# A change to a kernel

A Trainium2 kernel in Tile. Each change is traced through the code before it is run; then its result is given, and at the end why.

## The inputs

From the reference program:

~~~python
kernel_name = 'mk_perceiver_d1_seqx_r2_6fbb17'
~~~

The reference program's inputs, by name, type and shape:

~~~text
x: float32 [4, 128, 512]
ctx_1024: float32 [4, 2048, 512]
L0_xattn_w_proj: float32 [512, 512]
L0_xattn_b_proj: float32 [512]
L0_attn_norm_w: float32 [512]
L0_attn_W_in: float32 [512, 192]
L0_attn_b_in: float32 [192]
L0_attn_W_x: float32 [64, 64]
L0_attn_b_x: float32 [64]
L0_attn_W_dt: float32 [64, 64]
L0_attn_b_dt: float32 [64]
L0_attn_W_out: float32 [64, 512]
L0_attn_b_out: float32 [512]
L0_ffn_gate_w: float32 [8, 512]
L0_ffn_gate_bias: float32 [8]
L0_ffn_w1: float32 [8, 512, 512]
L0_ffn_w3: float32 [8, 512, 512]
L0_ffn_w2: float32 [8, 512, 512]
L0_ffn_sw1: float32 [1024, 512]
L0_ffn_sw3: float32 [1024, 512]
L0_ffn_sw2: float32 [512, 1024]
~~~

## The kernel

This version passes the check below. Parts that the changes do not touch are left out, as marked.

~~~python
# ... lines 1 to 4 stand in the diff
from concourse import mybir
from concourse._compat import with_exitstack
from concourse.masks import make_identity
F32 = mybir.dt.float32
F16 = mybir.dt.float16
F32R = mybir.dt.float32r
BF16 = mybir.dt.bfloat16
I32 = mybir.dt.int32
U32 = mybir.dt.uint32
AF = mybir.ActivationFunctionType
ALU = mybir.AluOpType
AX = mybir.AxisListType
PSUM = bass.MemoryType.PSUM
P = 128
B = 4
T = 128
S = 2048
D = 512
H = 16
HD = D // H
G = 4
KC = D // P
SC = S // P
NS = 64
E = 8
I = 512
NSH = 2
NU = (2 * B * T + E * (P - 1)) // P
SCALE = 1.0 / math.sqrt(HD)
@with_exitstack
def perceiver_layer(
    ctx: ExitStack,
    tc: tile.TileContext,
    x,
    ctx_k,
    ctx_v,
    w_proj,
# ... lines 42 to 54 stand in the diff
    w3,
    w2,
    sw1,
    sw3,
    sw2,
    out,
):
    nc = tc.nc
# ... lines 63 to 70 stand in the diff
    ident16 = const.tile([P, P], F16, name="ident16")
    nc.vector.tensor_copy(ident16, ident)
    ones = const.tile([P, P], F32, name="ones")
    nc.vector.memset(ones, 1.0)
    ones_bf = const.tile([P, P], BF16, name="ones_bf")
    nc.vector.memset(ones_bf, 1.0)
    tri = const.tile([P, P], BF16, name="tri")
    nc.gpsimd.affine_select(
        tri, ones_bf, pattern=[[1, P]], compare_op=ALU.is_gt, fill=0.0, base=0,
        channel_multiplier=-1,
    )
    rank = const.tile([P, E], F32, name="rank")
    for e in range(E):
        nc.vector.memset(rank[:, e : e + 1], float(E - e))
    unit_sb = const.tile([P, NU], F32, name="unit_sb")
    for u in range(NU):
        nc.vector.memset(unit_sb[:, u : u + 1], float(u))
    xs = [state.tile([P, D], F32, name=f"x_{b}") for b in range(B)]
    gates = [state.tile([P, 2], F32, name=f"gates_{b}") for b in range(B)]
    hot = [[state.tile([P, E], F32, name=f"hot_{b}_{n}") for n in range(2)] for b in range(B)]
    mask = [state.tile([P, E], BF16, name=f"mask_{b}") for b in range(B)]
    xfs = [state.tile([P, D], F32, name=f"xf_{b}") for b in range(B)]
    xfT = [state.tile([P, KC, B * T], F32R, name=f"xfT_{n}") for n in range(2)]
    pos = state.tile([P, 2 * B], U32, name="pos")
    eid = state.tile([P, NU], I32, name="eid")
    xg = dram.tile([NU * P, D], F32, name="xg")
    yg = dram.tile([NU * P, D], F32, name="yg")
    for b in range(B):
        nc.scalar.dma_start(xs[b], x[b])
    loaded = {}
# ... lines 101 to 107 stand in the diff
    aconst = rctx.enter_context(tc.tile_pool(name="aconst", bufs=1, side="right"))
    work = rctx.enter_context(tc.tile_pool(name="work", bufs=1, side="right"))
    def load_const(src, shape, name):
        t = aconst.tile(shape, F32, name=name)
        nc.scalar.dma_start(t, src)
        return t
    w_proj_sb = load_const(w_proj.rearrange("(c p) o -> p c o", p=P), [P, KC, D], "w_proj_sb")
# ... lines 115 to 280 stand in the diff
            return actx.enter_context(
# ... lines 282 to 292 stand in the diff
        zero = addp.tile([P, G, 2, P], F32, tag="ad", name="zero")
        nc.vector.memset(zero[:, 0:2], 0.0)
        zero = zero[:, 0:2].rearrange("p a b c -> p (a b c)")
        nc.scalar.dma_start(
# ... lines 297 to 348 stand in the diff
            kh, kl = parts.pop(n)
            st = stacks[n % 3]
            for i, t in enumerate((kh, kh, kl)):
                for j in range(G):
                    nc.sync.dma_start(
# ... lines 354 to 399 stand in the diff
            b, g = divmod(n, G)
            m = scal.tile([P, G], F32, tag="m", name=f"m_{n}")
            nc.vector.tensor_reduce(m, mx.pop(n), axis=AX.X, op=ALU.max, negate=True)
            row = q3s[b][:, g * G : (g + 1) * G, 96:98]
            nc.vector.tensor_scalar(row[:, :, 0], m, 1.0 / MAXROW, None, op0=ALU.mult)
# ... lines 405 to 520 stand in the diff
        dp = fctx.enter_context(tc.tile_pool(name="dispatch", bufs=1, reuse_waits="tile"))
        sp = fctx.enter_context(tc.tile_pool(name="split", bufs=4, reuse_waits="tile"))
        gp = fctx.enter_context(tc.tile_pool(name="gather", bufs=4, reuse_waits="tile"))
        ps_a = fctx.enter_context(tc.tile_pool(name="ps_a", bufs=2, space=PSUM, reuse_waits="tile"))
        ps_c = fctx.enter_context(tc.tile_pool(name="ps_c", bufs=2, space=PSUM, reuse_waits="tile"))
        ps_x = fctx.enter_context(tc.tile_pool(name="ps_x", bufs=1, space=PSUM, reuse_waits="tile"))
        ps_y = fctx.enter_context(tc.tile_pool(name="ps_y", bufs=2, space=PSUM, reuse_waits="tile"))
        def split(src, shape, tag, name, hi_on, lo_on, bufs=None):
            hi = sp.tile(shape, F32R, tag=tag + "h", bufs=bufs, name=f"h_{name}")
            lo = sp.tile(shape, F32R, tag=tag + "l", bufs=bufs, name=f"l_{name}")
            (hi_on.copy if hi_on is nc.scalar else hi_on.tensor_copy)(hi, src)
            lo_on.tensor_tensor(lo, src, hi.bitcast(F32), op=ALU.subtract)
            return hi, lo
        def split_weights(n):
            return [
                split(t, [P, KC, 512], "w", f"w{n}_{i}", (nc.scalar, nc.vector, nc.scalar)[i],
                      (nc.gpsimd, nc.gpsimd, nc.vector)[i])
                for i, t in enumerate(loaded.pop(n))
            ]
        def product(ps, terms):
            n = len(terms)
            for i, ((lh, ll), (rh, rl)) in enumerate(terms):
                nc.tensor.matmul(ps, lhsT=lh, rhs=rh, start=(i == 0), stop=False)
                nc.tensor.matmul(ps, lhsT=lh, rhs=rl, start=False, stop=False)
                nc.tensor.matmul(ps, lhsT=ll, rhs=rh, start=False, stop=(i == n - 1))
        def part(pair, *idx):
            return tuple(t[(slice(None),) + idx] for t in pair)
        def dispatch():
            pc = ps_y.tile([P, B + 1, E], F32, tag="y", name="counts")
            tot = dp.tile([P, E], BF16, name="tot")
            for b in range(B):
                before = [(tri, mask[b])] + ([(ones_bf, tot)] if b else [])
# ... lines 553 to 557 left out
                if b:
                    nc.vector.tensor_tensor(nxt, tot, mask[b], op=ALU.add)
                else:
                    nc.vector.tensor_copy(nxt, mask[b])
                tot = nxt
            nc.tensor.matmul(pc[:, B, :], lhsT=ones_bf, rhs=tot, start=True, stop=True)
            cnt = dp.tile([P, B + 1, E], F32, name="cnt")
            nc.vector.tensor_copy(cnt, pc)
            nb = dp.tile([P, E], F32, name="nb")
            nc.vector.tensor_scalar(nb, cnt[:, B, :], 0.0, None, op0=ALU.is_gt)
            for k in range(1, B):
                nc.vector.scalar_tensor_tensor(
                    nb, cnt[:, B, :], float(k * P), nb, op0=ALU.is_gt, op1=ALU.add
                )
            last = dp.tile([P, E], F32, name="last")
            nc.vector.tensor_tensor_scan(last, ones[:, :E], nb, 0.0, ALU.mult, ALU.add)
            first = dp.tile([P, E], F32, name="first")
            nc.vector.tensor_tensor(first, last, nb, op=ALU.subtract)
            ge = dp.tile([P, NU, E - 1], F32, name="ge")
            nc.vector.tensor_tensor(
                ge,
                last[:, : E - 1].unsqueeze(1).to_broadcast([P, NU, E - 1]),
                unit_sb.unsqueeze(2).to_broadcast([P, NU, E - 1]),
# ... lines 581 to 583 left out
            nc.vector.tensor_reduce(ef, ge, axis=AX.X, op=ALU.add)
            nc.vector.tensor_copy(eid, ef)
            place = dp.tile([P, B, E], F32, name="place")
            for b in range(B):
                nc.vector.scalar_tensor_tensor(
                    place[:, b, :], first, float(P), cnt[:, b, :], op0=ALU.mult, op1=ALU.add
                )
                for n in range(2):
                    at = dp.tile([P, E], F32, name=f"at_{b}_{n}")
                    nc.vector.tensor_tensor(at, place[:, b, :], hot[b][n], op=ALU.mult)
                    pf = dp.tile([P, 1], F32, name=f"pf_{b}_{n}")
                    nc.vector.tensor_reduce(pf, at, axis=AX.X, op=ALU.add)
                    nc.vector.tensor_copy(pos[:, 2 * b + n : 2 * b + n + 1], pf)
                    nc.gpsimd.indirect_dma_start(
                        xg[:, :],
                        bass.IndirectOffsetOnAxis(ap=pos[:, 2 * b + n : 2 * b + n + 1], axis=0),
# ... lines 600 to 602 left out
        def shared_inner(n, w):
            hs = (
                hp.tile([P, KC, B * T], F32R, tag="hTh", bufs=1, name=f"hTh_{n}"),
                hp.tile([P, KC, B * T], F32R, tag="hTl", bufs=1, name=f"hTl_{n}"),
            )
            for ic in range(I // P):
                cols = slice(ic * P, (ic + 1) * P)
# ... lines 610 to 621 left out
        def shared_outer(n, w, hs):
            for b in range(B):
                py = ps_y.tile([P, D], F32, tag="y", name=f"ys_{n}_{b}")
                tok = slice(b * T, (b + 1) * T)
                product(py, [(part(hs, ic, tok), part(w[2], ic)) for ic in range(KC)])
                nc.vector.tensor_tensor(xs[b], py, xs[b], op=ALU.add)
                if n == NSH - 1:
                    nc.sync.dma_start(out[b], xs[b])
        def load_unit(u):
# ... lines 631 to 633 left out
            load_weights(NSH + u, [
                w[bass.ds(r, 1)].rearrange("e p c i -> (e p) c i") for w in (w1, w3, w2)
            ])
        def rows_of(u):
            t = gp.tile([P, D], F32, tag="xg", bufs=3, name=f"xg_{u}")
            nc.sync.dma_start(t, xg[u * P : (u + 1) * P, :])
            return t
        def turned(src, tag, name):
            pt = ps_x.tile([P, KC, P], F32, tag="x", name=f"pt_{name}")
            for c in range(KC):
                nc.tensor.transpose(pt[:, c, :], src[:, c * P : (c + 1) * P], ident)
            return split(pt, [P, KC, P], tag, name, nc.scalar, nc.vector, 2)
        def unit_inner(u, w, xt):
            pa = ps_a.tile([P, I], F32, tag="a", name=f"ua_{u}")
            pc = ps_c.tile([P, I], F32, tag="c", name=f"uc_{u}")
            for ps, wt in ((pa, w[0]), (pc, w[1])):
                product(ps, [(part(xt, c), part(wt, c)) for c in range(KC)])
            h = hp.tile([P, I], F32, tag="sl", name=f"usl_{u}")
            nc.scalar.activation(h, pa, AF.Silu)
            nc.vector.tensor_tensor(h, pc, h, op=ALU.mult)
            return h
        def unit_outer(u, w, ht):
            py = ps_y.tile([P, D], F32, tag="y", name=f"uy_{u}")
            product(py, [(part(ht, ic), part(w[2], ic)) for ic in range(KC)])
            y = gp.tile([P, D], F32, tag="yo", bufs=2, name=f"yo_{u}")
            nc.scalar.copy(y, py)
            nc.scalar.dma_start(yg[u * P : (u + 1) * P, :], y)
        def combine():
            for b in range(B):
                for n in range(2):
                    r = gp.tile([P, D], F32, tag="r", bufs=3, name=f"r_{b}_{n}")
                    nc.gpsimd.indirect_dma_start(
# ... lines 666 to 668 left out
                        bass.IndirectOffsetOnAxis(ap=pos[:, 2 * b + n : 2 * b + n + 1], axis=0),
                    )
                    nc.vector.scalar_tensor_tensor(
                        xs[b], r, gates[b][:, n : n + 1], xs[b], op0=ALU.mult, op1=ALU.add
# ... lines 673 to 676 left out
        hs = shared_inner(0, w)
        load_unit(1)
        shared_outer(0, w, hs)
# ... lines 680 to 682 left out
        for u in range(NU):
# ... lines 684 to 687 left out
            else:
                load_weights(1, [sw1[1], sw3[1], sw2[1]])
            if prev is not None:
                unit_outer(*prev)
            ht = turned(h, "ht", f"h_{u}")
            prev = (u, w, ht)
            w = split_weights(NSH + u + 1 if u + 1 < NU else 1)
        unit_outer(*prev)
        hs = shared_inner(1, w)
        combine()
        shared_outer(1, w, hs)
def _laid_out(np, x, ctx, w_proj, b_proj, norm_w, w_in, b_in, w_x, b_x, w_dt, b_dt, w_out, b_out,
              gate_w, gate_b, w1, w3, w2, sw1, sw3, sw2):
    def up(w):
        return w.reshape(-1, I, KC, P).transpose(0, 3, 2, 1)
    return {
        "x": x,
        "ctx_k": ctx.transpose(0, 2, 1).reshape(B, G, P, S),
        "ctx_v": ctx.reshape(B, SC, P, G, P).transpose(0, 3, 2, 1, 4),
        "w_proj": w_proj.T,
# ... lines 708 to 720 stand in the diff
        "w3": up(w3),
        "w2": w2.reshape(E, D, KC, P).transpose(0, 3, 2, 1),
        "sw1": up(sw1),
        "sw3": up(sw3),
        "sw2": sw2.reshape(D, NSH, KC, P).transpose(1, 3, 2, 0),
    }
def kernel(**inputs):
    import numpy as np
    import concourse.bacc as bacc
    from concourse.bass_utils import run_bass_kernel_spmd
    g = {k: np.asarray(v) for k, v in inputs.items()}
    names = (
        "x", "ctx_1024", "L0_xattn_w_proj", "L0_xattn_b_proj", "L0_attn_norm_w", "L0_attn_W_in",
        "L0_attn_b_in", "L0_attn_W_x", "L0_attn_b_x", "L0_attn_W_dt", "L0_attn_b_dt",
        "L0_attn_W_out", "L0_attn_b_out", "L0_ffn_gate_w", "L0_ffn_gate_bias", "L0_ffn_w1",
# ... lines 736 to 739 left out
    for name, a in _laid_out(np, *(g[n] for n in names)).items():
        a = np.ascontiguousarray(a)
        arrays[f"in_{name}_dram"] = a
        args.append(
            nc.dram_tensor(
# ... lines 745 to 747 left out
    args.append(nc.dram_tensor("out_0_dram", (B, T, D), F32, kind="ExternalOutput").ap())
# ... lines 749 to 752 left out
~~~

## The check

Each version is built for the chip and then run in the instruction-level simulator with its race detector on. The run must end, and the outputs must be finite and agree with the reference within bounds. A version can fail by a data race, a semaphore race, a deadlock, NaN or inf, wrong values, a read of memory that it has not written, or a refusal by the build. The simulator fills memory that was never written with NaN and refuses most reads of bytes that still belong to an earlier tile. Tile gives a tile its slot at its first write; tiles of one tag take their slots in the order in which the code first writes them, while other ready work may be reordered; a deadlock over slots is found when the kernel is built. The race detector takes semaphore waits and drains, with what follows from them, as order. Queue order serves between TensorE's matmuls and transposes, except in the row-tile case below; on another engine it does not order a compute instruction's write after an earlier compute instruction's read, whatever the distance. It also counts as data races, when nothing orders them, two engines on one PSUM bank and 32-partition quadrant, reads included; two matmuls from different row tiles of one tiling mode into one bank and quadrant; and two Pool instructions in which different Q7 cores both read or both write the same 16 partitions, the cores being counted from each operand's start partition. A wait on an engine's compute instruction covers its earlier compute instructions. Most reads of SBUF or PSUM bytes last written under another tensor's name are refused, padding included.

## Change 1, to the kernel above

~~~diff
--- before.py
+++ after.py
@@ -1,4 +1,5 @@
 import math
+from collections import deque
 from contextlib import ExitStack
 import concourse.bass as bass
 import concourse.tile as tile
@@ -42,13 +43,12 @@
     b_proj,
     norm_w,
     w_in,
-    b_in,
-    w_x,
+    b_uz,
+    b_g,
+    w_xdt,
     b_x,
-    w_dt,
     b_dt,
     w_out,
-    b_out,
     gate_w,
     gate_b,
     w1,
@@ -63,8 +63,8 @@
     const = ctx.enter_context(tc.tile_pool(name="const", bufs=1))
     state = ctx.enter_context(tc.tile_pool(name="state", bufs=1))
     dram = ctx.enter_context(tc.tile_pool(name="dram", bufs=1, space=bass.MemoryType.DRAM))
-    small = ctx.enter_context(tc.tile_pool(name="small", bufs=3))
-    ring = ctx.enter_context(tc.tile_pool(name="ring", bufs=4))
+    small = ctx.enter_context(tc.tile_pool(name="small", bufs=2))
+    ring = ctx.enter_context(tc.tile_pool(name="ring", bufs=2))
     ps_m = ctx.enter_context(tc.tile_pool(name="ps_m", bufs=1, space=PSUM))
     ident = const.tile([P, P], F32, name="ident")
     make_identity(nc, ident)
@@ -101,7 +101,8 @@
     def load_weights(n, srcs):
         loaded.setdefault(n, [])
         for i, src in enumerate(srcs):
-            t = ring.tile([P, KC, 512], F32, tag="w", name=f"w_{n}_{len(loaded[n])}")
+            tag = "kv"[(3 * n + len(loaded[n])) % 2] if n else "kkv"[len(loaded[n])]
+            t = ring.tile([P, KC, 512], F32, tag=tag, name=f"w_{n}_{len(loaded[n])}")
             nc.sync.dma_start(t, src)
             loaded[n].append(t)
     rctx = ExitStack()
@@ -115,166 +116,247 @@
     b_proj_sb = load_const(b_proj.partition_broadcast(P), [P, D], "b_proj_sb")
     norm_w_sb = load_const(norm_w, [P, KC], "norm_w_sb")
     w_in_sb = load_const(w_in, [P, KC, 3 * NS], "w_in_sb")
-    b_in_sb = load_const(b_in, [NS, 3], "b_in_sb")
-    w_x_sb = load_const(w_x, [NS, NS], "w_x_sb")
+    nc.vector.tensor_tensor(
+        w_in_sb, w_in_sb, norm_w_sb.unsqueeze(2).to_broadcast([P, KC, 3 * NS]), op=ALU.mult
+    )
+    b_uz_sb = load_const(b_uz, [P, 1], "b_uz_sb")
+    b_g_sb = load_const(b_g, [NS, 1], "b_g_sb")
+    w_xdt_sb = load_const(w_xdt, [P, NS], "w_xdt_sb")
     b_x_sb = load_const(b_x, [NS, 1], "b_x_sb")
-    w_dt_sb = load_const(w_dt, [NS, NS], "w_dt_sb")
     b_dt_sb = load_const(b_dt, [NS, 1], "b_dt_sb")
-    w_out_sb = load_const(w_out, [NS, D], "w_out_sb")
-    b_out_sb = load_const(b_out.partition_broadcast(P), [P, D], "b_out_sb")
+    w_out_sb = load_const(w_out, [NS + 1, D], "w_out_sb")
+    hs1 = aconst.tile([NS + 1, P], F32, name="hs1")
+    nc.vector.memset(hs1[NS : NS + 1], 1.0)
     gate_w_sb = load_const(gate_w, [P, KC, E], "gate_w_sb")
     gate_b_sb = load_const(gate_b.partition_broadcast(P), [P, E], "gate_b_sb")
     hb_dt = aconst.tile([NS, 1], F32, name="hb_dt")
     nc.vector.tensor_scalar(hb_dt, b_dt_sb, 0.5, None, op0=ALU.mult)
-    def rsqrt(src, eps, name):
-        w = small.tile([P, 1], F32, tag="rs_w", name=f"rs_w_{name}")
-        nc.vector.tensor_scalar(w, src, eps, None, op0=ALU.add)
-        i = small.tile([P, 1], I32, tag="rs_i", name=f"rs_i_{name}")
+    hb_g = aconst.tile([NS, 1], F32, name="hb_g")
+    nc.vector.tensor_scalar(hb_g, b_g_sb, 0.5, None, op0=ALU.mult)
+    def rsqrt(w, n, name):
+        i = small.tile([P, n], I32, tag="rs_i", name=f"rs_i_{name}")
         nc.vector.tensor_scalar(i, w.bitcast(I32), 1, None, op0=ALU.logical_shift_right)
-        g = small.tile([P, 1], I32, tag="rs_g", name=f"rs_g_{name}")
+        yield 0.07
+        g = small.tile([P, n], I32, tag="rs_g", name=f"rs_g_{name}")
         nc.vector.tensor_scalar(g, i, -1, 0x5F3759DF, op0=ALU.mult, op1=ALU.add)
-        nh = small.tile([P, 1], F32, tag="rs_h", name=f"rs_h_{name}")
+        nh = small.tile([P, n], F32, tag="rs_h", name=f"rs_h_{name}")
         nc.vector.tensor_scalar(nh, w, -0.5, None, op0=ALU.mult)
+        yield 0.14
         r = g.bitcast(F32)
-        for n in range(3):
-            t = small.tile([P, 1], F32, tag="rs_t", name=f"rs_t_{name}_{n}")
-            nc.vector.scalar_tensor_tensor(t, r, nh, r, op0=ALU.mult, op1=ALU.mult)
-            r2 = small.tile([P, 1], F32, tag="rs_r", name=f"rs_r_{name}_{n}")
+        for k in range(3):
+            t = small.tile([P, n], F32, tag="rs_t", name=f"rs_t_{name}_{k}")
+            nc.vector.tensor_tensor(t, r, r, op=ALU.mult)
+            yield 0.07
+            nc.vector.tensor_tensor(t, t, nh, op=ALU.mult)
+            yield 0.07
+            r2 = small.tile([P, n], F32, tag=f"rs_r{k}", name=f"rs_r_{name}_{k}")
             nc.vector.scalar_tensor_tensor(r2, t, 1.5, r, op0=ALU.add, op1=ALU.mult)
+            yield 0.07
             r = r2
         return r
-    def layernorm(src, name):
+    def moments(mv, src, name):
         st = small.tile([P, 6], F32, tag="st", name=f"st_{name}")
         nc.vector.bn_stats(st, src)
-        mv = small.tile([P, 2], F32, tag="mv", name=f"mv_{name}")
+        yield 0.6
         nc.vector.bn_aggr(mv, st)
-        return mv[:, 0:1], rsqrt(mv[:, 1:2], 1e-5, name)
-    def normalised(dst, src, name):
-        mean, rs = layernorm(src, name)
-        nc.vector.tensor_scalar(dst, src, mean, rs, op0=ALU.subtract, op1=ALU.mult)
+        yield 0.07
     def transposed(src, name):
         pt = ps_m.tile([P, KC, P], F32, tag="m", name=f"pt_{name}")
         for c in range(KC):
             nc.tensor.transpose(pt[:, c, :], src[:, c * P : (c + 1) * P], ident)
         return pt
     atT = {}
+    kept = {"bank": False, "xr": False}
+    def take(what="bank"):
+        while kept[what]:
+            yield 0.0
+        kept[what] = True
+    def settle(n):
+        for _ in range(n):
+            yield 0.0
+    def give(what="bank"):
+        kept[what] = False
     def after_attention(b):
         xb = xs[b]
+        nc.gpsimd.tensor_tensor(xb, xb, b_proj_sb, op=ALU.add)
+        yield from settle(2)
+        yield from take()
         pp = ps_m.tile([P, D], F32, tag="m", name=f"pp_{b}")
         for c in range(KC):
             nc.tensor.matmul(
                 pp, lhsT=atT[b][:, c, :], rhs=w_proj_sb[:, c, :], start=(c == 0),
                 stop=(c == KC - 1),
             )
-        nc.gpsimd.tensor_tensor(xb, xb, b_proj_sb, op=ALU.add)
+            yield 0.0
         nc.vector.tensor_tensor(xb, pp, xb, op=ALU.add)
-        y = work.tile([P, D], F32, tag="y", name=f"y_{b}")
-        normalised(y, xb, f"y{b}")
-        yield
-        st = small.tile([P, 6], F32, tag="st", name=f"st_r{b}")
-        nc.vector.bn_stats(st, y)
-        mv = small.tile([P, 2], F32, tag="mv", name=f"mv_r{b}")
-        nc.vector.bn_aggr(mv, st)
-        ms = small.tile([P, 1], F32, tag="ms", name=f"ms_{b}")
+        give()
+        yield 0.6
+        mv = small.tile([P, 2], F32, tag="mv", name=f"mv_y{b}")
+        yield from moments(mv, xb, f"y{b}")
+        w = small.tile([P, 2], F32, tag="w2", name=f"w_y{b}")
+        nc.vector.tensor_scalar(w[:, 0:1], mv[:, 1:2], 1e-5, None, op0=ALU.add)
+        yield 0.07
         nc.vector.scalar_tensor_tensor(
-            ms, mv[:, 0:1], mv[:, 0:1], mv[:, 1:2], op0=ALU.mult, op1=ALU.add
+            w[:, 1:2], w[:, 0:1], 1e-8, mv[:, 1:2], op0=ALU.mult, op1=ALU.add
         )
-        rr = rsqrt(ms, 1e-8, f"r{b}")
+        yield 0.07
+        rs = yield from rsqrt(w, 2, f"y{b}")
+        yield from take("xr")
         xr = work.tile([P, D], F32, tag="xr", name=f"xr_{b}")
-        nc.vector.tensor_scalar(xr, y, rr, None, op0=ALU.mult)
-        nc.gpsimd.tensor_tensor(xb, xb, y, op=ALU.add)
-        nc.gpsimd.tensor_tensor(xb, xb, b_out_sb, op=ALU.add)
-        yield
+        nc.vector.tensor_scalar(
+            xr, xb, mv[:, 0:1], rs[:, 1:2], op0=ALU.subtract, op1=ALU.mult
+        )
+        yield 0.45
+        ab = small.tile([P, 2], F32, tag="ab", name=f"ab_{b}")
+        nc.vector.tensor_scalar(ab[:, 0:1], rs[:, 0:1], 1.0, None, op0=ALU.add)
+        nc.vector.tensor_tensor(ab[:, 1:2], rs[:, 0:1], mv[:, 0:1], op=ALU.mult)
+        yield 0.14
+        nc.vector.tensor_scalar(
+            xb, xb, ab[:, 0:1], ab[:, 1:2], op0=ALU.mult, op1=ALU.subtract
+        )
+        yield 0.45
+        yield from settle(2)
+        yield from take()
         pt = transposed(xr, f"xr{b}")
+        give("xr")
+        yield 0.0
         xrT = work.tile([P, KC, P], F32, tag="tT", name=f"xrT_{b}")
-        nc.vector.tensor_tensor(
-            xrT, pt, norm_w_sb.unsqueeze(2).to_broadcast([P, KC, P]), op=ALU.mult
-        )
-        yield
-        pu = ps_m.tile([NS, 3, P], F32, tag="m", name=f"pu_{b}")
-        for f in range(3):
+        nc.scalar.copy(xrT, pt)
+        give()
+        yield 0.0
+        yield from settle(3)
+        yield from take()
+        pu = ps_m.tile([P, 2, P], F32, tag="m", name=f"pu_{b}")
+        for f, rows in ((0, P), (1, NS)):
             for c in range(KC):
                 nc.tensor.matmul(
-                    pu[:, f, :],
-                    lhsT=w_in_sb[:, c, f * NS : (f + 1) * NS],
+                    pu[:rows, f, :],
+                    lhsT=w_in_sb[:, c, f * P : f * P + rows],
                     rhs=xrT[:, c, :],
                     start=(c == 0),
                     stop=(c == KC - 1),
                 )
-        uzg = work.tile([NS, 3, P], F32, tag="uzg", name=f"uzg_{b}")
-        nc.vector.tensor_tensor(
-            uzg, pu, b_in_sb.unsqueeze(2).to_broadcast([NS, 3, P]), op=ALU.add
-        )
-        yield
+            yield 0.0
+        uz = work.tile([P, P], F32, tag="uz", name=f"uz_{b}")
+        nc.vector.tensor_scalar(uz, pu[:, 0, :], b_uz_sb, None, op0=ALU.add)
+        sg = work.tile([NS, 2, P], F32, tag="sg", name=f"sg_{b}")
+        nc.scalar.activation(sg[:, 1, :], pu[:NS, 1, :], AF.Tanh, bias=hb_g, scale=0.5)
+        give()
+        yield 0.25
+        yield from settle(2)
+        yield from take()
         pd = ps_m.tile([NS, 2, P], F32, tag="m", name=f"pd_{b}")
-        nc.tensor.matmul(pd[:, 0, :], lhsT=w_x_sb, rhs=uzg[:, 0, :], start=True, stop=True)
-        nc.tensor.matmul(pd[:, 1, :], lhsT=w_dt_sb, rhs=uzg[:, 1, :], start=True, stop=True)
+        for f in range(2):
+            rows = slice(f * NS, (f + 1) * NS)
+            nc.tensor.matmul(
+                pd[:, f, :], lhsT=w_xdt_sb[rows], rhs=uz[rows], start=True, stop=True
+            )
+        yield 0.0
         ut = work.tile([NS, P], F32, tag="ut", name=f"ut_{b}")
         nc.scalar.activation(ut, pd[:, 0, :], AF.Tanh, bias=b_x_sb)
-        sg = work.tile([NS, 2, P], F32, tag="sg", name=f"sg_{b}")
         nc.scalar.activation(sg[:, 0, :], pd[:, 1, :], AF.Tanh, bias=hb_dt, scale=0.5)
-        nc.scalar.activation(sg[:, 1, :], uzg[:, 2, :], AF.Tanh, scale=0.5)
-        yield
+        give()
+        yield 0.0
+        yield from settle(3)
         keep = work.tile([NS, P], F32, tag="keep", name=f"keep_{b}")
         nc.vector.tensor_scalar(keep, sg[:, 0, :], -0.5, 0.5, op0=ALU.mult, op1=ALU.add)
+        yield 0.14
         nc.vector.tensor_scalar(sg, sg, 0.5, 0.5, op0=ALU.mult, op1=ALU.add)
+        yield 0.2
         nc.vector.tensor_tensor(ut, ut, sg[:, 0, :], op=ALU.mult)
-        hs = work.tile([NS, P], F32, tag="hs", name=f"hs_{b}")
+        yield 0.2
+        hs = hs1[:NS]
         nc.vector.tensor_tensor_scan(hs, keep, ut, 0.0, ALU.mult, ALU.add)
+        yield 0.2
         nc.vector.tensor_tensor(hs, hs, sg[:, 1, :], op=ALU.mult)
-        yield
+        yield 0.2
+        yield from settle(2)
+        yield from take()
         pp = ps_m.tile([P, D], F32, tag="m", name=f"po_{b}")
-        nc.tensor.matmul(pp, lhsT=hs, rhs=w_out_sb, start=True, stop=True)
+        nc.tensor.matmul(pp, lhsT=hs1, rhs=w_out_sb, start=True, stop=True)
+        yield 0.0
         nc.vector.tensor_tensor(xb, pp, xb, op=ALU.add)
+        give()
+        yield 0.6
+        mf = small.tile([P, 2], F32, tag="mv", name=f"mv_f{b}")
+        yield from moments(mf, xb, f"f{b}")
+        wf = small.tile([P, 1], F32, tag="wf", name=f"w_f{b}")
+        nc.vector.tensor_scalar(wf, mf[:, 1:2], 1e-5, None, op0=ALU.add)
+        yield 0.07
+        rf = yield from rsqrt(wf, 1, f"f{b}")
         xf = xfs[b]
-        normalised(xf, xb, f"f{b}")
-        yield
+        nc.vector.tensor_scalar(xf, xb, mf[:, 0:1], rf, op0=ALU.subtract, op1=ALU.mult)
+        yield 0.45
+        yield from settle(2)
+        yield from take()
         pt = transposed(xf, f"xf{b}")
+        yield 0.0
         xT = work.tile([P, KC, P], F32, tag="tT", name=f"xT_{b}")
-        nc.vector.tensor_copy(xT, pt)
+        nc.scalar.copy(xT, pt)
+        give()
+        yield 0.0
+        yield from settle(3)
         tok = slice(b * T, (b + 1) * T)
-        nc.scalar.copy(xfT[0][:, :, tok], xT)
+        nc.vector.tensor_copy(xfT[0][:, :, tok], xT)
         nc.gpsimd.tensor_tensor(
             xfT[1][:, :, tok], xT, xfT[0][:, :, tok].bitcast(F32), op=ALU.subtract
         )
-        yield
+        yield 0.33
+        yield from take()
         pg = ps_m.tile([P, E], F32, tag="m", name=f"pg_{b}")
         for c in range(KC):
             nc.tensor.matmul(
                 pg, lhsT=xT[:, c, :], rhs=gate_w_sb[:, c, :], start=(c == 0),
                 stop=(c == KC - 1),
             )
+        yield 0.0
         gm = small.tile([P, 1], F32, tag="gm", name=f"gm_{b}")
         nc.vector.tensor_reduce(gm, pg, axis=AX.X, op=ALU.max, negate=True)
+        yield 0.09
         ex = small.tile([P, E], F32, tag="ex", name=f"ex_{b}")
         gs = small.tile([P, 1], F32, tag="gs", name=f"gs_{b}")
         nc.scalar.activation(ex, pg, AF.Exp, bias=gm, accum_out=gs)
-        yield
+        give()
+        yield 0.0
+        yield from settle(2)
         gr = small.tile([P, 1], F32, tag="gr", name=f"gr_{b}")
         nc.vector.reciprocal(gr, gs)
+        yield 0.07
         nc.vector.tensor_scalar(ex, ex, gr, None, op0=ALU.mult)
+        yield 0.1
         sel = small.tile([P, E], F32, tag="sel", name=f"sel_{b}")
         nc.vector.tensor_tensor(sel, ex, gate_b_sb, op=ALU.add)
+        yield 0.1
         for n in range(2):
             top = small.tile([P, 1], F32, tag="top", name=f"top_{b}_{n}")
             nc.vector.tensor_reduce(top, sel, axis=AX.X, op=ALU.max)
+            yield 0.1
             key = small.tile([P, E], F32, tag="key", name=f"key_{b}_{n}")
             nc.vector.scalar_tensor_tensor(
                 key, sel, top, rank, op0=ALU.is_equal, op1=ALU.mult
             )
+            yield 0.13
             kmax = small.tile([P, 1], F32, tag="kmax", name=f"kmax_{b}_{n}")
             nc.vector.tensor_reduce(kmax, key, axis=AX.X, op=ALU.max)
+            yield 0.1
             oh = hot[b][n]
             nc.vector.tensor_scalar(oh, rank, kmax, None, op0=ALU.is_equal)
+            yield 0.1
             if n == 0:
                 nc.vector.scalar_tensor_tensor(
                     sel, oh, -3.0e38, sel, op0=ALU.mult, op1=ALU.add
                 )
+                yield 0.1
+        nc.vector.tensor_tensor(mask[b], hot[b][0], hot[b][1], op=ALU.add)
+        yield 0.1
+        for n in range(2):
             eg = small.tile([P, E], F32, tag="eg", name=f"eg_{b}_{n}")
-            nc.vector.tensor_tensor(eg, ex, oh, op=ALU.mult)
+            nc.vector.tensor_tensor(eg, ex, hot[b][n], op=ALU.mult)
+            yield 0.1
             nc.vector.tensor_reduce(gates[b][:, n : n + 1], eg, axis=AX.X, op=ALU.add)
-        nc.vector.tensor_tensor(mask[b], hot[b][0], hot[b][1], op=ALU.add)
+            yield 0.1
     NG = B * G
+    PACE = 0.36
     MAXROW = 256.0
     with ExitStack() as actx:
         def pool(name, bufs, **kw):
@@ -282,11 +364,11 @@
                 tc.tile_pool(name=name, bufs=bufs, reuse_waits="tile", **kw)
             )
         stackp = pool("stack", 1)
-        kp = pool("kparts", 1)
+        kp = pool("kparts", 2)
         probp = pool("prob", 3)
-        addp = pool("add", 4)
+        addp = pool("add", 3)
         qp = pool("q", 2)
-        scal = pool("scal", 4)
+        scal = pool("scal", 2)
         ps_s = pool("ps_s", 2, space=PSUM)
         ps_t = pool("ps_t", 2, space=PSUM)
         ps_o = pool("ps_o", 1, space=PSUM)
@@ -297,52 +379,78 @@
             xg.rearrange("(u p) d -> p u d", p=P), zero.unsqueeze(1).to_broadcast([P, NU, D])
         )
         stacks = [stackp.tile([98, G, S], F16, name=f"stack_{i}") for i in range(3)]
+        row = addp.tile([P, G, 2, P], F32, tag="ad", name="row")
+        row = row.rearrange("p a b c -> p (a b c)").bitcast(F16)[96:98, 0:512]
+        nc.vector.memset(row, MAXROW)
         for t in stacks:
-            nc.vector.memset(t[96:98], MAXROW)
-        ks, vs, parts, exps, qs, mts, q3s, prs, adds, pos_, mx = ({} for _ in range(11))
+            nc.sync.dma_start(
+                t[96:98].rearrange("p g (a c) -> p (g a) c", c=512),
+                row.unsqueeze(1).to_broadcast([2, 16, 512]),
+            )
+        ks, vs, parts, exps, qs, mts, q3s, prs, adds, pos_, mx, pts = ({} for _ in range(12))
         def load_k(n):
             if n < NG:
-                ks[n] = ring.tile([P, S], F32, tag="w", name=f"k_{n}")
-                nc.sync.dma_start(ks[n], ctx_k[n // G, n % G])
-            elif n - NG < 3:
-                load_weights(0, [(sw1, sw3, sw2)[n - NG][0]])
+                ks[n] = ring.tile([P, S], F32, tag="k", name=f"k_{n}")
+                nc.scalar.dma_start(ks[n], ctx_k[n // G, n % G])
+            elif n - NG < 2:
+                load_weights(0, [(sw1, sw3)[n - NG][0]])
         def load_v(n):
             if n < NG:
-                vs[n] = ring.tile([P, SC, P], F32, tag="w", name=f"v_{n}")
-                nc.sync.dma_start(vs[n], ctx_v[n // G, n % G])
-        def square(n):
-            if n >= NG:
-                return
-            kh = kp.tile([P, S], F16, tag="kh", name=f"kh_{n}")
-            ss = scal.tile([P, 1], F32, tag="ss", name=f"ss_{n}")
-            nc.scalar.activation(kh.bitcast(BF16), ks[n], AF.Square, accum_out=ss)
-            sb = scal.tile([P, 1], BF16, tag="sb", name=f"sb_{n}")
+                vs[n] = ring.tile([P, SC, P], F32, tag="v", name=f"v_{n}")
+                nc.scalar.dma_start(vs[n], ctx_v[n // G, n % G])
+        def prepare(n):
+            ss = scal.tile([P, 2], F32, tag="ss", name=f"ss_{n}")
+            for i in range(2):
+                c = slice(i * S // 2, (i + 1) * S // 2)
+                junk = scal.tile([P, S // 2], BF16, tag="junk", bufs=1, name=f"sq_{n}_{i}")
+                nc.scalar.activation(
+                    junk, ks[n][:, c], AF.Square, accum_out=ss[:, i : i + 1]
+                )
+                yield from settle((4, 3)[i])
+            sb = scal.tile([P, 2], BF16, tag="sb", name=f"sb_{n}")
             nc.vector.tensor_copy(sb, ss)
+            yield 0.07
+            yield from settle(1)
+            yield from take()
             pq = ps_m.tile([P, 1], F32, tag="m", name=f"pq_{n}")
-            nc.tensor.matmul(pq, lhsT=ones_bf, rhs=sb, start=True, stop=True)
+            for i in range(2):
+                nc.tensor.matmul(
+                    pq, lhsT=ones_bf, rhs=sb[:, i : i + 1], start=(i == 0), stop=(i == 1)
+                )
+            yield 0.0
             hb = scal.tile([P, 1], I32, tag="hb", name=f"hb_{n}")
             nc.vector.tensor_scalar(
-                hb, pq.bitcast(I32), 24, None, op0=ALU.logical_shift_right
-            )
-            up = scal.tile([P, 2], I32, tag="up", name=f"up_{n}")
-            nc.vector.tensor_scalar(up[:, 0:1], hb, -1, 204, op0=ALU.mult, op1=ALU.add)
-            nc.vector.tensor_scalar(up[:, 1:2], hb, 46, None, op0=ALU.add)
+                hb, pq.bitcast(I32), 24, 23,
+                op0=ALU.logical_shift_right, op1=ALU.logical_shift_left,
+            )
+            give()
+            yield 0.07
             sc = scal.tile([P, 2], I32, tag="sc", name=f"sc_{n}")
-            nc.vector.tensor_scalar(sc, up, 23, None, op0=ALU.logical_shift_left)
-            ex = scal.tile([P, 1], F32, tag="ex", name=f"exs_{n}")
+            nc.vector.tensor_scalar(
+                sc[:, 0:1], hb, -1, 204 << 23, op0=ALU.mult, op1=ALU.add
+            )
+            nc.vector.tensor_scalar(sc[:, 1:2], hb, 46 << 23, None, op0=ALU.add)
+            yield 0.14
+            ex = scal.tile([P, 1], F32, tag="ex", bufs=6, name=f"exs_{n}")
+            exps[n] = ex
+            kh = kp.tile([P, S], F16, tag="kh", name=f"kh_{n}")
+            k = ks[n]
+            for i in range(2):
+                c = slice(i * S // 2, (i + 1) * S // 2)
+                nc.vector.tensor_scalar(
+                    k[:, c], k[:, c], sc[:, 0:1].bitcast(F32), None, op0=ALU.mult
+                )
+                yield 0.65
+                nc.scalar.copy(kh[:, c], k[:, c])
             nc.vector.tensor_scalar(ex, sc[:, 1:2].bitcast(F32), SCALE, None, op0=ALU.mult)
-            parts[n] = (kh, sc[:, 0:1].bitcast(F32))
-            exps[n] = ex
-        def split_k(n):
-            if n >= NG:
-                return
-            kh, sig = parts[n]
-            k = ks.pop(n)
-            nc.vector.tensor_scalar(k, k, sig, None, op0=ALU.mult)
-            nc.scalar.copy(kh, k)
+            yield 0.07
             kl = kp.tile([P, S], F16, tag="kl", name=f"kl_{n}")
-            nc.gpsimd.tensor_tensor(kl, k, kh, op=ALU.subtract)
             parts[n] = (kh, kl)
+        def low_part(n, i):
+            if n < NG:
+                kh, kl = parts[n]
+                c = slice(i * S // 4, (i + 1) * S // 4)
+                nc.gpsimd.tensor_tensor(kl[:, c], ks[n][:, c], kh[:, c], op=ALU.subtract)
         def stack(n):
             if n >= NG:
                 return
@@ -354,46 +462,50 @@
                         st[i * HD : (i + 1) * HD, j, :], t[j * HD : (j + 1) * HD, :]
                     )
         def queries(b):
-            if b >= B:
-                return
-            mean, rs = layernorm(xs[b], f"q{b}")
-            r16 = small.tile([P, 1], F32, tag="r16", name=f"r16_{b}")
-            nc.vector.tensor_scalar(r16, rs, 16.0, None, op0=ALU.mult)
+            yield from take("xr")
             xn = work.tile([P, D], F32, tag="xr", name=f"xn_{b}")
-            nc.vector.tensor_scalar(xn, xs[b], mean, r16, op0=ALU.subtract, op1=ALU.mult)
+            nc.vector.tensor_scalar(
+                xn, xs[b], qmv[b][:, 0:1], qrs[:, b : b + 1], op0=ALU.subtract, op1=ALU.mult
+            )
+            yield 0.45
             q3 = qp.tile([P, H, 98], F16, tag="q3", name=f"q3_{b}")
             xh = xn.rearrange("p (h d) -> p h d", h=H)
             nc.scalar.copy(q3[:, :, 0:HD], xh)
+            yield 0.0
             nc.scalar.copy(q3[:, :, 2 * HD : 3 * HD], xh)
             nc.vector.tensor_tensor(
                 q3[:, :, HD : 2 * HD], xh, q3[:, :, 0:HD], op=ALU.subtract
             )
             q3s[b] = q3
-        def turn_q(n, rows, dst):
+            give("xr")
+            yield 0.6
+        def turn_q(n98, n96):
+            pt = ps_t.tile([98, 2, G, P], F16, tag="t", name=f"tq_{n98}_{n96}")
+            todo = [(0, n98, 98, mts), (1, n96, 96, qs)]
+            todo = [t for t in todo if 0 <= t[1] < NG]
+            for i, n, rows, dst in todo:
+                b, g = divmod(n, G)
+                for j in range(G):
+                    nc.tensor.transpose(
+                        pt[:rows, i, j, :], q3s[b][:, g * G + j, 0:rows], ident16
+                    )
+            for i, n, rows, dst in todo:
+                dst[n] = qp.tile([rows, G, P], F16, tag=f"q{rows}", name=f"q{rows}_{n}")
+                nc.scalar.copy(dst[n], pt[:rows, i])
+        def scores(n, q, j):
             if n >= NG:
                 return
-            b, g = divmod(n, G)
-            pt = ps_m.tile([rows, G, P], F16, tag="m", name=f"pq{rows}_{n}")
-            for j in range(G):
-                nc.tensor.transpose(pt[:, j, :], q3s[b][:, g * G + j, 0:rows], ident16)
-            t = qp.tile([rows, G, P], F16, tag=f"q{rows}", name=f"q{rows}_{n}")
-            nc.vector.tensor_copy(t, pt)
-            dst[n] = t
-        def scores(n, q, heads):
-            if n >= NG:
-                return
-            if q == 0 and heads[0] == 0:
+            if q == 0 and j == 0:
                 mx[n] = scal.tile([P, G, 4], F32, tag="mx", bufs=2, name=f"mx_{n}")
-            for j in heads:
-                ps = ps_s.tile([P, 512], F32, tag="s", name=f"s_{n}_{q}_{j}")
-                nc.tensor.matmul(
-                    ps,
-                    lhsT=qs[n][:, j, :],
-                    rhs=stacks[n % 3][0:96, j, q * 512 : (q + 1) * 512],
-                    start=True,
-                    stop=True,
-                )
-                nc.vector.tensor_reduce(mx[n][:, j, q : q + 1], ps, axis=AX.X, op=ALU.max)
+            ps = ps_s.tile([P, 512], F32, tag="s", name=f"s_{n}_{q}_{j}")
+            nc.tensor.matmul(
+                ps,
+                lhsT=qs[n][:, j, :],
+                rhs=stacks[n % 3][0:96, j, q * 512 : (q + 1) * 512],
+                start=True,
+                stop=True,
+            )
+            nc.vector.tensor_reduce(mx[n][:, j, q : q + 1], ps, axis=AX.X, op=ALU.max)
         def maxima(n):
             if n >= NG:
                 return
@@ -405,116 +517,169 @@
             nc.vector.scalar_tensor_tensor(
                 row[:, :, 1], m, 1.0 / MAXROW, row[:, :, 0], op0=ALU.mult, op1=ALU.subtract
             )
-        def exponentials(n, q, half):
-            if half == 0:
+        def exponentials(n, q, j):
+            if j == 0:
                 prs[n, q] = probp.tile([P, G, 4, P], F32, tag="pr", name=f"pr_{n}_{q}")
-            pt = ps_t.tile([P, 2, 4, P], F32, tag="t", name=f"t_{n}_{q}_{half}")
-            for i in range(2):
-                j = 2 * half + i
-                for c in range(4):
-                    s0 = (4 * q + c) * P
-                    nc.tensor.matmul(
-                        pt[:, i, c, :],
-                        lhsT=stacks[n % 3][:, j, s0 : s0 + P],
-                        rhs=mts[n][:, j, :],
-                        start=True,
-                        stop=True,
-                    )
-            nc.scalar.activation(
-                prs[n, q][:, 2 * half : 2 * half + 2], pt, AF.Exp, scale=exps[n]
-            )
-            if half == 1:
+            if j % 2 == 0:
+                pts[0] = ps_t.tile([P, 2, 4, P], F32, tag="t", name=f"t_{n}_{q}_{j}")
+            for c in range(4):
+                s0 = (4 * q + c) * P
+                nc.tensor.matmul(
+                    pts[0][:, j % 2, c, :],
+                    lhsT=stacks[n % 3][:, j, s0 : s0 + P],
+                    rhs=mts[n][:, j, :],
+                    start=True,
+                    stop=True,
+                )
+            if j % 2 == 1:
+                nc.scalar.activation(
+                    prs[n, q][:, j - 1 : j + 1], pts[0], AF.Exp, scale=exps[n]
+                )
+            if j == 3:
                 ad = addp.tile([P, G, 2, P], F32, tag="ad", name=f"ad_{n}_{q}")
                 nc.gpsimd.tensor_tensor(
                     ad, prs[n, q][:, :, 0:2, :], prs[n, q][:, :, 2:4, :], op=ALU.add
                 )
                 adds[n, q] = ad
-        def values(n, q):
-            if q == 0:
+        def values(n, q, c):
+            if q == 0 and c == 0:
                 pos_[n] = ps_o.tile([P, 2, P], F32, tag="o", name=f"o_{n}")
-            pr = prs.pop((n, q))
-            for c in range(4):
-                for j in range(G):
-                    cols = slice(j * HD, (j + 1) * HD)
-                    nc.tensor.matmul(
-                        pos_[n][cols, 0, :],
-                        lhsT=vs[n][:, 4 * q + c, cols],
-                        rhs=pr[:, j, c, :],
-                        start=(q == 0 and c == 0),
-                        stop=(q == 3 and c == 3),
-                        tile_position=(0, j * HD),
-                    )
-        def row_sums(n, q):
-            ad = adds.pop((n, q))
-            for c in range(2):
-                for j in range(G):
-                    cols = slice(j * HD, (j + 1) * HD)
-                    nc.tensor.matmul(
-                        pos_[n][cols, 1, :],
-                        lhsT=ones[:, cols],
-                        rhs=ad[:, j, c, :],
-                        start=(q == 0 and c == 0),
-                        stop=(q == 3 and c == 1),
-                        tile_position=(0, j * HD),
-                    )
+            for j in range(G):
+                cols = slice(j * HD, (j + 1) * HD)
+                nc.tensor.matmul(
+                    pos_[n][cols, 0, :],
+                    lhsT=vs[n][:, 4 * q + c, cols],
+                    rhs=prs[n, q][:, j, c, :],
+                    start=(q == 0 and c == 0),
+                    stop=False,
+                    tile_position=(0, j * HD),
+                )
+        def row_sums(n, q, c):
+            for j in range(G):
+                cols = slice(j * HD, (j + 1) * HD)
+                nc.tensor.matmul(
+                    pos_[n][cols, 1, :],
+                    lhsT=ones[:, cols],
+                    rhs=adds[n, q][:, j, c, :],
+                    start=False,
+                    stop=(q == 3 and c == 1),
+                    tile_position=(0, j * HD),
+                )
         def normalise(n):
             b, g = divmod(n, G)
             if g == 0:
                 atT[b] = work.tile([P, KC, P], F32, tag="atT", name=f"atT_{b}")
             po = pos_.pop(n)
-            sm = work.tile([P, P], F32, tag="sm", name=f"sm_{n}")
-            nc.vector.reciprocal(sm, po[:, 1, :])
-            nc.vector.tensor_tensor(atT[b][:, g, :], po[:, 0, :], sm, op=ALU.mult)
-        for n in range(4):
+            at = atT[b][:, g, :]
+            nc.vector.reciprocal(at, po[:, 1, :])
+            yield 0.86
+            nc.vector.tensor_tensor(at, po[:, 0, :], at, op=ALU.mult)
+            yield 0.2
+        urgent, behind = [], deque()
+        credit = [0.0]
+        def step(g):
+            try:
+                credit[0] -= next(g)
+            except StopIteration:
+                (urgent if g in urgent else behind).remove(g)
+        def some(budget):
+            credit[0] = min(credit[0] + budget, 1.0)
+            for g in list(urgent):
+                step(g)
+            for g in list(behind):
+                if credit[0] <= 0:
+                    break
+                behind.rotate(-1)
+                step(g)
+        def all_of(g):
+            for _ in g:
+                pass
+        def finish(g):
+            while g in urgent or g in behind:
+                some(1.0)
+        for n in range(2):
             load_k(n)
-        queries(0)
+        qmv = [small.tile([P, 2], F32, name=f"qmv_{b}", bufs=1) for b in range(B)]
+        qw = small.tile([P, B], F32, name="qw", bufs=1)
+        for b in range(B):
+            all_of(moments(qmv[b], xs[b], f"q{b}"))
+            nc.vector.tensor_scalar(
+                qw[:, b : b + 1], qmv[b][:, 1:2], 1e-5, 1.0 / 256.0, op0=ALU.add, op1=ALU.mult
+            )
+        steps = rsqrt(qw, B, "q")
+        while True:
+            try:
+                next(steps)
+            except StopIteration as e:
+                qrs = e.value
+                break
+        all_of(queries(0))
         for n in range(2):
-            square(n)
-            split_k(n)
+            all_of(prepare(n))
+            for i in range(4):
+                low_part(n, i)
+            load_k(n + 2)
             stack(n)
-        turn_q(0, 96, qs)
-        rest = iter(())
-        for n in range(-1, NG + 1):
+        turn_q(-1, 0)
+        turn_q(-1, 1)
+        actx.enter_context(tc.manual_schedule(engines=None))
+        LEAD, LAG = 4, 10
+        preps = {n: prepare(n) for n in range(2, NG)}
+        urgent.append(preps[2])
+        norm = None
+        for x in range(-16 - LEAD, 16 * NG + LAG + 4):
+            n, i = divmod(x, 16)
+            q, j = divmod(i, 4)
+            ny, iy = divmod(x + 16 + LEAD, 16)
+            nz, iz = divmod(x - LAG, 16)
             live = 0 <= n < NG
-            if n >= 1:
-                values(n - 1, 3)
-                for q in range(4):
-                    row_sums(n - 1, q)
+            if i == 14 and n >= -1:
+                load_k(n + 5)
+            if i == 1 and n >= 0:
+                stack(n + 2)
+                if n + 2 < NG:
+                    ks.pop(n + 2)
+            if i == 2 and n >= 0:
+                load_v(n)
+            if i == 12 and n == NG - 1:
+                load_weights(0, [sw2[0]])
+            if i == 5 and n + 4 < NG:
+                urgent.append(preps[n + 4])
+            if i == 5 and -1 <= n < NG - 3:
+                finish(preps[n + 3])
+            if i == 2 and n % G == 1 and n // G + 1 < B:
+                qg = queries(n // G + 1)
+                urgent.append(qg)
             if live:
-                turn_q(n, 98, mts)
-            if n >= 0:
-                stack(n + 2)
-            for q in range(4):
-                if live:
-                    exponentials(n, q, 0)
-                scores(n + 1, q, (0, 1))
-                if live:
-                    exponentials(n, q, 1)
-                scores(n + 1, q, (2, 3))
-                if q == 0 and n >= 1:
-                    normalise(n - 1)
-                    if n % G == 0:
-                        for _ in rest:
-                            pass
-                        rest = after_attention(n // G - 1)
-                if q == 1:
-                    if n >= 0:
-                        load_k(n + 4)
-                    load_v(n + 1)
-                    turn_q(n + 2, 96, qs)
-                if live and q > 0:
-                    values(n, q - 1)
-                if q == 2:
-                    square(n + 3)
-                if q == 3:
-                    maxima(n + 1)
-                    split_k(n + 3)
-                    if n % G == 1:
-                        queries(n // G + 1)
-                if n >= 0:
-                    next(rest, None)
-        for _ in rest:
-            pass
+                exponentials(n, q, j)
+            scores(ny, iy // 4, iy % 4)
+            some(PACE)
+            if n >= -1 and i in (5, 7, 9, 11):
+                low_part(n + 3, (i - 5) // 2)
+            if iy == 15:
+                maxima(ny)
+            if i == 13 and n + 1 < NG and n >= -1:
+                if n % G == 1 and n // G + 1 < B:
+                    finish(qg)
+                turn_q(n + 1, n + 3)
+            if 0 <= nz < NG:
+                if iz == 0 and nz >= 1:
+                    finish(norm)
+                    if nz % G == 0:
+                        behind.append(after_attention(nz // G - 1))
+                for u in range(16):
+                    if u * 13 // 16 == iz:
+                        values(nz, u // 4, u % 4)
+                for u in range(8):
+                    if (4 * (u // 2) + u % 2 + (0 if u < 6 else -1)) == iz:
+                        row_sums(nz, u // 2, u % 2)
+                if iz == 12:
+                    norm = normalise(nz)
+                    urgent.append(norm)
+        finish(norm)
+        behind.append(after_attention(B - 1))
+        while urgent or behind:
+            some(1.0)
     rctx.close()
     with ExitStack() as fctx:
         hp = fctx.enter_context(tc.tile_pool(name="h", bufs=2, reuse_waits="tile"))
@@ -708,13 +873,12 @@
         "b_proj": b_proj.reshape(1, D),
         "norm_w": norm_w.reshape(KC, P).T,
         "w_in": w_in.reshape(KC, P, 3 * NS).transpose(1, 0, 2),
-        "b_in": b_in.reshape(3, NS).T,
-        "w_x": w_x,
+        "b_uz": b_in[: 2 * NS].reshape(2 * NS, 1),
+        "b_g": b_in[2 * NS :].reshape(NS, 1),
+        "w_xdt": np.concatenate([w_x, w_dt]),
         "b_x": b_x.reshape(NS, 1),
-        "w_dt": w_dt,
         "b_dt": b_dt.reshape(NS, 1),
-        "w_out": w_out,
-        "b_out": b_out.reshape(1, D),
+        "w_out": np.concatenate([w_out, b_out.reshape(1, D)]),
         "gate_w": gate_w.reshape(E, KC, P).transpose(2, 1, 0),
         "gate_b": gate_b.reshape(1, E),
         "w1": up(w1),
~~~

### Trace

1. The diff, in order.
- Arguments and layout: `b_uz` [128,1], `b_g` [64,1], `w_xdt` = `w_x` stacked on `w_dt` [128,64], `w_out` with `b_out` as row 64.
- Pools: `small` 3→2, `ring` 4→2 with tags "k" and "v".
- Constants: `norm_w` folded into `w_in_sb`; `hs1` [65,128] with a row of ones; `hb_g`.
- `rsqrt` and `moments` become generators; `take`/`give` guard the `ps_m` bank and tag "xr".
- `after_attention`: merged norms, new `pu` [128,2,128], `pd` matmuls on `rows` slices, ScalarE evacuations.
- Attention pools: `kparts` 2, `add` 3, `scal` 2; stack rows 96:98 filled by DMA from `row`.
- `prepare`, `low_part`, `turn_q` (now in `ps_t`), per-head `scores`/`exponentials`, `values`/`row_sums` flags, `normalise`.
- New loop over `x` under `manual_schedule`.

2. The `pd` matmuls. The loop is `for f in range(2): rows = slice(f * NS, (f + 1) * NS)` with `lhsT=w_xdt_sb[rows], rhs=uz[rows]`.
- f=0: operands on partitions 0..63, output `pd[:, 0, :]`, bytes 0..511.
- f=1: operands on partitions 64..127, output `pd[:, 1, :]`, bytes 512..1023.
- Both have K=64 and M=64. The Trainium skill, "TensorE: Matmul & The Clock Gate", states that the row of the tile position follows the start partition of `lhsT`/`rhs`, and the column follows the output's start partition. The positions are (0,0) and (64,0): two row tiles of one 64×64 mode.
- `pd` is `[NS, 2, P]` F32, 1 KiB per partition, one tile in one bank. Both outputs cover partitions 0..63, quadrants 0 and 1.
- In the passing code `w_x_sb`, `w_dt_sb`, `uzg[:, 0, :]` and `uzg[:, 1, :]` all started at partition 0, so both matmuls used one row tile.

3. Does anything order the two? The Trainium skill, "PSUM — Partial Sum Buffer", states that different row tiles may not access one bank together and that software must synchronise them. It records error 1004 for such writes. Tile gives two TensorE instructions queue order only, which the check does not accept across row tiles.
- An indirect order would need f=1 to wait on another engine's instruction that itself waited on f=0.
- f=1 reads `uz[64:128]`, written by the single `tensor_scalar(uz, pu[:, 0, :], b_uz_sb, ...)`, which precedes f=0.
- No yield stands between the two matmuls. The readers of `pd`, the Tanh activations into `ut` and `sg[:, 0, :]`, come after both.
- The pair is unordered on every schedule: a data race in one bank, quadrants 0 and 1.

4. When it is reached. `after_attention(0)` is appended at nz=4, iz=0, that is x − 10 = 64, x=74. The `pd` pair follows some tens of steps later. Faults in the build or before that point would come first, so they are traced next.

5. `values` and `row_sums` flags. `pos_[n]` is 1 KiB in one bank; head j writes quadrant j.
- `values` u runs at iz = u·13//16: u=0,1 at iz 0; u=15 at iz 12.
- `row_sums` u runs at iz 0,1,4,5,8,9,11,12.
- At iz 0, `values(nz,0,0)` with `start=True` is written before `row_sums(nz,0,0)`. It clears the bits of the whole bank in each quadrant, so the first `start=False` row sum finds clear bits on columns 128..255 and overwrites.
- All use row position 0 with K=128, so queue order serves. The last write is `row_sums` u=7 with `stop=True`.
- Is `prs[nz,q]` written in time? It is complete at i=4q+3. The first use of q=3 is u=12 at iz 9, x = 16nz+19, after 16nz+15.

6. Slots of "pr" (3) and "ad" (3). `prs` with global index m=4n+q is first written at x=4m+1.
- Last `values` read: q=0 at iz 2 (x offset 12), q=1 at iz 5 (15), q=2 at iz 8 (18), q=3 at iz 12 (22).
- The slot passes to m+3, written at offsets 13, 17, 21, 25. Each is later than the last read.
- `adds` are written at 4m+3; last reads at offsets 11, 15, 19, 22; reuse at 15, 19, 23, 27. `zero` and `row` hold two slots only until their DMAs end.

7. Ring tag "k", 2 slots. `load_k(n + 5)` is written at i=14 of trip n and needs the slot of k[n+3], whose last reader is `low_part(n + 3, 3)` at i=11. At n=−1, k4 follows k2's low parts at i=5..11.
- n=11 loads `sw1`, n=12 loads `sw3`, both tag "k" by `"kkv"`. `sw3` takes k15's slot, freed at n=12, i=11.
- Tag "v": `load_v(n)` at i=2 needs v[n−2], last read at x=16(n−2)+22, earlier.
- `sw2` at n=15, i=12 needs v14, last read at x=246; the load is at 252.
- The expert phase alternates "kv"; `load_unit`'s first uses lie partly in lines left out.

8. Stacks. `stack(n + 2)` at i=1 overwrites stack (n−1)%3, whose last reader is `exponentials(n−1,3,3)` at x=16n−1. `scores` of group n+2 starts at iy=0, which is i=12 of trip n, after the stack. `parts[n+2]` was finished at i=5 of trip n−1. `row` is memset on partitions 96:98, 512 F16, and only that slice is read; 16 × 512 = G·S = 8192 elements per partition.

9. `turn_q` at i=13. `maxima(ny)` runs at iy=15, i=11 with ny=n+1, so columns 96:98 of `q3` exist before `turn_q(n + 1, n + 3)`. For n%4=1, n+3 lies in the next batch, and `finish(qg)` precedes it. `qs[0]`, `qs[1]` come from the prologue, `qs[2]` from n=−1. `exps` lives from trip n−4 to trip n, five groups, within `bufs=6`.

10. Arithmetic. `hb` = (bits>>24)<<23 has at most 7 significant bits; (204−k)<<23 is exact in fp32 and under 2^31 for any realistic k. For the merged norm, mean y² = var/(var+ε), so (x−μ)/sqrt(var + 1e-8·(var+ε)) equals y·rr, matching `w[:, 1:2]`. `xb·(1+rs) − rs·μ` equals xb + y. `rsqrt((var+ε)/256)` equals 16·rs. The ones row of `hs1` adds `b_out`.

11. The `pu` matmuls use all 128 rows at position 0. The second group's start clears bits of a finished group only. VectorE and ScalarE both read `pu`; Tile serialises two engines on one bank within a tensor.

12. Weighing. Slots, indices, flags and arithmetic close in steps 5 to 11. The SBUF total cannot be formed from the printed lines; `kparts` grows by 8 KiB while `add` shrinks by 4 KiB and several `work` tiles go. The certain fault is that of steps 2 and 3: two matmuls from row tiles 0 and 64 into the single bank of `pd`, with queue order only. The forecast is a data race at batch 0's `pd`.

Verdict before the run: it fails with a data race (chance of passing: 7 in 100).

### Result

The version failed with a data race.

~~~text
PsumBankConflict: PSUM bank conflict (core 0): PE WRITE(pd_0_2626) and the earlier PE WRITE(pd_0_2626) both use PSUM bank 0, partitions 0-31, and nothing orders them: the earlier instruction is PE instruction #1999 and engine PE is only synchronized with PE instructions through #1980. PSUM collision: two Tensor Engine matmuls from different row tiles (stationary operands at SBUF partitions 0 and 64, tiling mode 64x64) write the same PSUM bank quadrant (partitions 0-63 and 0-63) without ordering. The PE array runs different row tiles of one tiling mode concurrently; on trn2 this is NRT error 1004 (PSUM_COLLISION) at 4 or more fp32 columns per matmul and silently wrong sums at 1-2 columns.
Prior Instruction I-2627 :  PE Matmult wait:S[DVE_49]>=324 out=[dt.float32@pd_0_2626_set:[[256, 64], [1, 128]]] in=[dt.float32@uz_0_2548_set:[[128, 64], [1, 128]], dt.float32@w_xdt_sb_163_set:[[64, 64], [1, 64]]] start_tensor_calc=True stop_tensor_calc=True tile_size=(64, 64) tile_position=(0, 0) 
Current Instruction I-2628 :  PE Matmult out=[dt.float32@pd_0_2626_set+128:[[256, 64], [1, 128]]] in=[dt.float32@uz_0_2548_set+8192:[[128, 64], [1, 128]], dt.float32@w_xdt_sb_163_set+4096:[[64, 64], [1, 64]]] start_tensor_calc=True stop_tensor_calc=True tile_size=(64, 64) tile_position=(64, 0) 
~~~

## Trying a fix

Steps 2 and 3 found it. I-2627 at `tile_position=(0, 0)` and I-2628 at `(64, 0)` write partitions 0-63 of `pd_0_2626`. PE #1999 is unordered because PE is synchronised only through #1980. Both contractions need one row tile; the counted PSUM pools already fill eight banks.

~~~diff
--- before.py
+++ after.py
@@ -122,5 +122,5 @@
     b_uz_sb = load_const(b_uz, [P, 1], "b_uz_sb")
     b_g_sb = load_const(b_g, [NS, 1], "b_g_sb")
-    w_xdt_sb = load_const(w_xdt, [P, NS], "w_xdt_sb")
+    w_xdt_sb = load_const(w_xdt, [P, 2 * NS], "w_xdt_sb")
     b_x_sb = load_const(b_x, [NS, 1], "b_x_sb")
     b_dt_sb = load_const(b_dt, [NS, 1], "b_dt_sb")
@@ -248,7 +248,7 @@
         pd = ps_m.tile([NS, 2, P], F32, tag="m", name=f"pd_{b}")
         for f in range(2):
-            rows = slice(f * NS, (f + 1) * NS)
+            cols = slice(f * NS, (f + 1) * NS)
             nc.tensor.matmul(
-                pd[:, f, :], lhsT=w_xdt_sb[rows], rhs=uz[rows], start=True, stop=True
+                pd[:, f, :], lhsT=w_xdt_sb[:, cols], rhs=uz, start=True, stop=True
             )
         yield 0.0
@@ -876,5 +876,5 @@
         "b_uz": b_in[: 2 * NS].reshape(2 * NS, 1),
         "b_g": b_in[2 * NS :].reshape(NS, 1),
-        "w_xdt": np.concatenate([w_x, w_dt]),
+        "w_xdt": np.block([[w_x, np.zeros_like(w_x)], [np.zeros_like(w_dt), w_dt]]),
         "b_x": b_x.reshape(NS, 1),
         "b_dt": b_dt.reshape(NS, 1),
~~~

Block-diagonal weights let both matmuls contract all 128 rows of `uz` at row position 0, where queue order serves. The added terms are zero times finite values, so the sums stay. `w_xdt_sb` grows by 256 bytes per partition; the printed tiles come to about 205.5 KiB, below the usable 208 KiB. The DRAM shape likely follows the array. A later fault that the first one hid, in the gating or expert phase, is the main risk. Chance of passing: 82 in 100.

The patched version passed the check.

The run confirms the block-diagonal layout and the larger tile. It also confirms that the DRAM tensor takes its shape from the array, which the try guessed from left-out lines. No chip ran it. The patch cures the fault without added waits. It gives up the chance of the two row tiles running together and adds 256 bytes per partition. "Both contractions need one row tile" is too strong: a wait between them would serve too. No printed place shows the same slip.

## Why change 1 failed

The deciding rule is in the Trainium skill, "PSUM — Partial Sum Buffer": matmuls from different row tiles may not write one PSUM bank and quadrant together, and software must order them. Queue order is not enough there. Before the change `w_x_sb`, `w_dt_sb` and `uzg` all started at partition 0, so both matmuls used one row tile and queue order served.

By the message a chip would be harmed, since each matmul writes 128 fp32 columns (not run).

The trace in hindsight. Steps 2 and 3 decided it. One remark in step 8 is false: at i=5 of trip n−1 only `prepare` has finished; `low_part` writes `kl` at i=5, 7, 9 and 11, so the data of `parts[n+2]` is complete at i=11, still before `stack(n + 2)`. The five groups of `exps` in step 9 are an upper bound: `prepare` starts at i=5 of trip n−4 but writes `ex` only at its fifteenth step or later.

Step 12 is also false where it says that the SBUF total cannot be formed: the tiles of the attention phase all stand in the kernel and the diff, and the try adds them up. The result settles the space doubt: the build accepted the kernel. The patched version changes only the layout and load of `w_xdt` and the `pd` matmuls, and it passed, so the slots, flags and arithmetic of steps 5 to 11 gave no fault in the simulator. The remark in step 7 on the expert phase rested on left-out lines and said so.

To carry over. When a change stacks two operands along partitions and slices them at starts such as 0 and 64, work out each matmul's row tile. Check whether matmuls from different row tiles write the same PSUM bank and quadrant with only queue order between them.
